# A change to a kernel

A Trainium2 kernel in Tile for eight cores. Each change is traced through the code before it is run; then its result is given, and at the end why.

## The inputs

From the reference program:

~~~python
kernel_name = 'mk_seq_preln_d2_jaxref_r4_616591'
~~~

The reference program's inputs, by name, type and shape, before any split over the cores:

~~~text
L0_attn_x: bfloat16 [4, 512, 1024]
L0_ffn_W_base: bfloat16 [1024, 1024]
L0_ffn_b_base: bfloat16 [1024]
L0_ffn_W_gate: bfloat16 [8, 1024]
L0_ffn_A: bfloat16 [8, 16, 1024]
L0_ffn_B: bfloat16 [8, 1024, 16]
L1_attn_wq_a: bfloat16 [256, 1024]
L1_attn_q_a_ln_w: bfloat16 [256]
L1_attn_wq_b: bfloat16 [4096, 256]
L1_attn_wkv_a: bfloat16 [128, 1024]
L1_attn_kv_a_ln_w: bfloat16 [64]
L1_attn_wkv_b: bfloat16 [6144, 64]
L1_attn_wo: bfloat16 [1024, 4096]
L1_ffn_W: bfloat16 [1024, 1024]
L1_ffn_b: bfloat16 [1024]
L1_ffn_A: bfloat16 [8, 16, 1024]
L1_ffn_B: bfloat16 [8, 1024, 16]
L1_ffn_router_W: bfloat16 [8, 1024]
L1_ffn_router_b: bfloat16 [8]
~~~

## The kernel

This version passes the check below. Parts that the changes do not touch are left out, as marked.

~~~python
import math
import ml_dtypes
import numpy as np
import concourse.bass as bass
from concourse import mybir
BF = mybir.dt.bfloat16
FH = mybir.dt.float16
F32 = mybir.dt.float32
I32 = mybir.dt.int32
# ... lines 10 to 16 stand in the diff
def input_shard_spec():
    return {
        "L0_ffn_W_base": (W8, None),
        "L0_ffn_W_gate": (None, W8),
        "L0_ffn_A": (None, None, W8),
        "L0_ffn_B": (None, W8, None),
        "L1_attn_wq_a": (None, W8),
        "L1_attn_wkv_a": (None, W8),
        "L1_attn_wq_b": (W8, None),
        "L1_attn_wkv_b": (W8, None),
        "L1_attn_wo": (None, W8),
        "L1_ffn_W": (W8, None),
        "L1_ffn_A": (None, None, W8),
        "L1_ffn_B": (None, W8, None),
        "L1_ffn_router_W": (None, W8),
    }
def _rope_tables():
    dim, base, factor = 64, 10000.0, 128.0
    def corr(r):
        return dim * math.log(2048 / (r * 2 * math.pi)) / (2 * math.log(base))
    low = max(math.floor(corr(32.0)), 0)
    high = min(math.ceil(corr(1.0)), dim - 1)
    hi = high + 0.001 if low == high else float(high)
    ramp = np.clip((np.arange(dim // 2, dtype=np.float32) - low) / (hi - low), 0.0, 1.0)
    keep = 1.0 - ramp
    extra = 1.0 / base ** (np.arange(0, dim, 2, dtype=np.float32) / dim)
    inv = extra / factor * (1.0 - keep) + extra * keep
    fr = np.outer(np.arange(512, dtype=np.float32), inv)
    emb = np.concatenate([fr, fr], -1)
    return np.cos(emb).astype(np.float32), np.sin(emb).astype(np.float32)
def _tables():
# ... lines 48 to 50 left out
    for k, (n, m) in enumerate(pairs):
# ... lines 52 to 64 left out
    m64 = np.zeros((128, 4, 16), np.float32)
    par = np.zeros((128, 128), np.float32)
    for i in range(128):
        h, q = i // 16, i % 16
        m64[i, h // 2, q] = 1.0
        par[i, (h % 2) * 64:(h % 2) * 64 + 64] = 1.0
    ch = np.concatenate([np.eye(128), m64.reshape(128, 64), par], 1).astype(np.float16)
# ... lines 72 to 81 left out
    pf = np.zeros((8, 128, 386), np.float32)
    mk = np.zeros((8, 128, 128), np.float32)
    q = p % 16
    for r in range(8):
        pos = np.tile(8 * np.arange(64) + r, 2)
        pf[r, :64, 0:128] = 1.0
        pf[r, 64:, 0:128] = cos[pos].T
        pf[r, :64, 128:256] = sin[pos].T
        pf[r, 64:, 128:256] = sin[pos].T
        pf[r, :, 256:320] = cos[pos]
        pf[r, :, 320:384] = sin[pos]
        inr = ((pos >= 179) & (pos < 511)).astype(np.float32) / 332.0
        for n2 in range(2):
            pf[r, n2 * 64:(n2 + 1) * 64, 384 + n2] = inr[:64]
        for rk in range(8):
            for ck in range(16):
                bad = (ck > q) | ((ck == q) & (rk > r))
                mk[r, :, rk * 16 + ck] = np.where(bad, 1e30, 0.0)
    return cb, ch, cf, pf, mk.astype(ml_dtypes.bfloat16)
def kernel(tc, ins, outs):
    nc = tc.nc
    out = outs[0]
    pid = nc.partition_id()
    cb_np, ch_np, cf_np, pf_np, mk_np = _tables()
    cb_d, ch_d, cf_d = nc.inline_tensor(cb_np, "tab_cb"), nc.inline_tensor(ch_np, "tab_ch"), nc.inline_tensor(cf_np, "tab_cf")
    pf_d, mk_d = nc.inline_tensor(pf_np, "tab_pf"), nc.inline_tensor(mk_np, "tab_mk")
    V, S, G, T = nc.vector, nc.scalar, nc.gpsimd, nc.tensor
    def bc(ap, shape):
        return ap.to_broadcast(shape)
# ... lines 111 to 121 stand in the diff
        w0 = kp.tile([128, 8, 1288], BF, name="w0")
        qa = kp.tile([128, 8, 448], BF, name="qa")
        wq = kp.tile([128, 8, 2, 768], FH, name="wq")
        wov = kp.tile([128, 8, 2, 1024], FH, name="wov")
        w1 = kp.tile([128, 8, 1288], BF, name="w1")
        kall = kp.tile([128, 2, 8, 128], FH, name="kall")
        rall = kp.tile([2, 2, 8, 8], F32, name="rall")
        e16 = kp.tile([128, 8192], BF, name="e16")
        won = e16[:, 0:4096].rearrange("p (b v) -> p b v", b=8)
        woT = e16[:, 4096:8192].rearrange("p (h d) -> p h d", h=4)
        yall = [e16[:].rearrange("p (r d) -> p r d", r=8),
                wq[:].rearrange("p r a f -> p (r a f)")[:, 0:8192].bitcast(BF).rearrange("p (r d) -> p r d", r=8)]
        kp2 = gr[:].bitcast(FH).rearrange("p (t a k) -> p t a k", t=2, a=8)
        oT = w0[:].rearrange("p r f -> p (r f)")[:, 0:4096].bitcast(FH).rearrange("p (t h k) -> p t h k", t=2, h=16)
        cb = kp.tile([128, 960], BF, name="cb")
        ch = kp.tile([128, 320], FH, name="ch")
        cf = kp.tile([128, 162], F32, name="cf")
        pf = kp.tile([128, 386], F32, name="pf")
        mk = kp.tile([128, 128], BF, name="mk")
        x = kp.tile([128, 2, 1024], F32, name="x")
        idb, pmx, selg = cb[:, 0:128], cb[:, 128:320], cb[:, 320:960].rearrange("p (k c) -> p k c", k=10)
        idh, m64, par = ch[:, 0:128], ch[:, 128:192], ch[:, 192:320]
# ... lines 144 to 150 stand in the diff
            for src_, dst_, cst in ((y, z, 3.0), (z, dst, 12.0)):
                V.tensor_tensor(a, v, src_, op=ALU.mult)
                V.tensor_tensor(a, a, src_, op=ALU.mult)
                V.scalar_tensor_tensor(dst_, a, cst, src_, op0=ALU.subtract, op1=ALU.mult)
        with tc.collective(replica_groups=GROUP, sems=13,
                           shared_outs=[t[:] for t in (gr, w0, qa, wq, wov, w1, kall, rall, e16)]) as cc:
            sems = list(cc.sems)
            def bcast(k, dst, src, pat):
                inc = cc.remote_dma_broadcast_einops(dst, src, remote_sem=sems[k], repeat=pat)
                cc.wait_inc(sems[k], inc, acquire=[dst])
            xA = c4(BF, 2048, "xA")[:].rearrange("p (n l) -> p n l", n=4)
            xB = c4(BF, 2048, "xB")[:].rearrange("p (t l) -> p t l", t=2)
            xv = ins["L0_attn_x"].rearrange("b (c r) l -> r c b l", r=8)[bass.ds(pid, 1)].rearrange("o c b l -> (o c) b l")
            for lh in range(2):
                nc.sync.dma_start(out=xA[lh * 64:(lh + 1) * 64], in_=xv[:, :, lh * 512:(lh + 1) * 512])
            nc.scalar.dma_start(out=cf[:], in_=cf_d[:, :])
            nc.scalar.dma_start(out=ch[:], in_=ch_d[:, :])
            nc.scalar.dma_start(out=cb[:], in_=cb_d[:, :])
            n0 = c4(BF, 1664, "n0")
            n1 = c4(BF, 1536, "n1")
            n2_ = c4(BF, 2048, "n2")
            W0n, A0n, B0n, qan, kan = n0[:, 0:1024], n0[:, 1024:1152], n0[:, 1152:1280], n0[:, 1280:1536], n0[:, 1536:1664]
            W1n, A1n, B1n, gn = n1[:, 0:1024], n1[:, 1024:1152], n1[:, 1152:1280], n1[0:8, 1280:1536]
            qbn, qrhs, wvn = n2_[:, 0:1024], n2_[:, 1024:1792], n2_[:, 1792:2048]
            qan, gn = qan.rearrange("p (b d) -> p b d", b=2), gn.rearrange("p (b d) -> p b d", b=2)
            qbn, qrhs, wvn = qbn.rearrange("p (h d) -> p h d", h=4), qrhs.rearrange("p (h d) -> p h d", h=4), wvn.rearrange("p (h d) -> p h d", h=4)
            nc.sync.dma_start(out=W0n, in_=ins["L0_ffn_W_base"][:, :])
            nc.sync.dma_start(out=A0n, in_=ins["L0_ffn_A"].rearrange("e r d -> (e r) d"))
            nc.scalar.dma_start(out=B0n.rearrange("p (e r) -> p e r", e=8), in_=ins["L0_ffn_B"].rearrange("e o r -> o e r"))
# ... lines 180 to 182 left out
            for k in range(2):
                nc.sync.dma_start(out=xB[k * 64:(k + 1) * 64], in_=xvt[:, k])
# ... lines 185 to 187 left out
            G.memset(qrhs, 0.0)
            wkvb = ins["L1_attn_wkv_b"].rearrange("(h p) d -> p h d", p=192)
            nc.sync.dma_start(out=qrhs[0:64, :, 0:64], in_=wkvb[0:64])
            nc.sync.dma_start(out=wvn, in_=wkvb[64:192])
            qw16 = kp.tile([128, 2], BF, name="qw16")
            nc.sync.dma_start(out=qw16[:], in_=ins["L1_attn_q_a_ln_w"].rearrange("(b p) -> p b", p=128))
            nc.sync.dma_start(out=won, in_=ins["L1_attn_wo"].rearrange("(b p) v -> p b v", p=128))
            bia = kp.tile([1, 2, 1024], BF, name="bia")
            nc.sync.dma_start(out=bia[:, 0], in_=ins["L0_ffn_b_base"][:].unsqueeze(0))
            nc.sync.dma_start(out=bia[:, 1], in_=ins["L1_ffn_b"][:].unsqueeze(0))
            nc.sync.dma_start(out=pf[:], in_=pf_d[bass.ds(pid, 1)].rearrange("o p f -> (o p) f"))
            nc.sync.dma_start(out=mk[:], in_=mk_d[bass.ds(pid, 1)].rearrange("o p f -> (o p) f"))
            kw16 = kp.tile([128, 64], BF, name="kw16")
            nc.sync.dma_start(out=kw16[:], in_=ins["L1_attn_kv_a_ln_w"][:].unsqueeze(0).to_broadcast([128, 64]))
            rb16 = kp.tile([2, 8], BF, name="rb16")
            nc.sync.dma_start(out=rb16[:], in_=ins["L1_ffn_router_b"][:].unsqueeze(0).to_broadcast([2, 8]))
# ... lines 204 to 206 left out
            ones = kp.tile([1, 128], BF, name="ones")
            G.memset(ones[:], 1.0)
            warm = kp.tile([1, 1], F32, name="warm")
            G.memset(warm[:], 0.0)
            S.activation(warm[:], warm[:], ACT.Exp)
            st = wk.tile([128, 4, 6], F32, name="st", bufs=1)
            mv = wk.tile([128, 4, 2], F32, name="mv", bufs=1)
            for n in range(4):
                V.bn_stats(st[:, n], xA[:, n])
                V.bn_aggr(mv[:, n], st[:, n])
            me = wk.tile([128, 4, 2], F32, name="me", bufs=1)
            V.tensor_copy(me[:, :, 0], mv[:, :, 0])
            V.tensor_tensor(me[:, :, 1], mv[:, :, 0], mv[:, :, 0], op=ALU.mult)
            V.tensor_tensor(me[:, :, 1], me[:, :, 1], mv[:, :, 1], op=ALU.add)
            pst = ps_o([128, 8])
            T.matmul(pst[:], pairm, me[:].rearrange("p n k -> p (n k)"), start=True, stop=True)
            mr = wk.tile([128, 4, 2], F32, name="mr", bufs=1)
            V.tensor_copy(mr[:], pst[:].rearrange("p (n k) -> p n k", k=2))
            m2 = wk.tile([128, 4], F32, name="m2", bufs=1)
            V.tensor_tensor(m2[:], mr[:, :, 0], mr[:, :, 0], op=ALU.mult)
            V.tensor_tensor(m2[:], mr[:, :, 1], m2[:], op=ALU.subtract)
            rsqrt(mr[:, :, 1], m2[:], 1e-5, 4)
            hA = c4(FH, 2048, "hA")[:].rearrange("p (n l) -> p n l", n=4)
            psg = ps_o([64, 512])
            k = 0
            for n in range(3, -1, -1):
                w = 4 - n
                V.tensor_scalar(hA[:, n], xA[:, n], mr[:, n, 0:1], mr[:, n, 1:2], op0=ALU.subtract, op1=ALU.mult)
                prod = c4(FH, 2048, "prod")[:].rearrange("p (j l) -> p j l", j=4)
                V.tensor_tensor(prod[:, 0:w], bc(hA[:, n:n + 1], [128, w, 512]), hA[:, n:4], op=ALU.mult)
                base = sum(4 - j for j in range(n))
                for j in range(w):
                    T.matmul(psg[:], selg[:, base + j], prod[:, j], start=(k == 0), stop=(k == 9))
                    k += 1
            gs = c4(F32, 1024, "gs")
            S.copy(gs[0:16, 0:512], psg[0:16])
            V.tensor_copy(gs[0:16, 512:1024], psg[32:48])
            bcast(0, gr[:], gs[0:16, :], "R p f -> S (R p) f")
            hT = c4(FH, 2048, "hT")[:].rearrange("p (a j n c) -> p a j n c", a=2, j=4, n=4)
            for j in range(4):
                pt = ps_a([128, 4, 2, 64], FH)
                for n in range(4):
                    T.transpose(pt[:, n].rearrange("p a c -> p (a c)"), hA[:, n, j * 128:(j + 1) * 128], idh)
                S.copy(hT[:, :, j].rearrange("p a n c -> p n a c"), pt[:])
            s1 = c4(BF, 1288, "s1")
            pt = ps_a([128, 1024], BF)
            for b in range(8):
                T.transpose(pt[:, b * 128:(b + 1) * 128], W0n[:, b * 128:(b + 1) * 128], idb)
            S.copy(s1[:, 0:1024], pt[:])
            pt = ps_a([128, 1024], BF)
            T.transpose(pt[:, 0:128], B0n, idb)
            T.transpose(pt[:, 128:256], A0n, idb)
            T.transpose(pt[:, 256:264], gn[:, 0], idb[0:8, 0:8])
            T.transpose(pt[:, 264:272], gn[:, 1], idb[0:8, 0:8])
            V.tensor_copy(s1[:, 1024:1288], pt[:, 0:264])
# ... lines 262 to 268 stand in the diff
            S.copy(s2[:, 0:256], pt[:, 0:256])
            pk = ps_a([128, 192], F32)
            T.matmul(pk[:], kan, pmx, start=True, stop=True)
            V.tensor_copy(s2[:, 256:448], pk[:])
            bcast(2, qa[:], s2[:], "R p f -> S p R f")
            qw = kp.tile([128, 2], F32, name="qw")
            V.tensor_scalar(qw[:], qw16[:], -SM_SCALE, None, op0=ALU.mult)
            s3 = c4(FH, 1536, "s3")[:].rearrange("p (a f) -> p a f", a=2)
# ... lines 277 to 288 stand in the diff
                for pr in range(2):
                    for hh in range(2):
                        h = pr * 2 + hh
                        pt = ps_a([128, 1024], BF)
# ... lines 293 to 304 stand in the diff
                for b in range(8):
                    T.transpose(pt[:, b * 128:(b + 1) * 128], W1n[:, b * 128:(b + 1) * 128], idb)
                S.copy(s5[:, 0:1024], pt[:])
                pt = ps_a([128, 1024], BF)
                T.transpose(pt[:, 0:128], B1n, idb)
                T.transpose(pt[:, 128:256], A1n, idb)
                V.tensor_copy(s5[:, 1024:1280], pt[:, 0:256])
            pg = ps_o([128, 8, 16])
            for b in range(8):
                T.matmul(pg[:, b], gr[:, b * 128:(b + 1) * 128], selr, start=True, stop=True)
            gv = pg[:].rearrange("p b (m n) -> p b n m", m=4)
            mx = wk.tile([128, 8, 4], F32, name="mx", bufs=1)
            V.tensor_reduce(mx[:], gv, axis=AX.X, op=ALU.max)
            e = wk.tile([128, 2, 8, 16], F32, name="e", bufs=1)
            em = lambda k: e[:, k].rearrange("p b (m n) -> p b m n", m=4)
            en = lambda k: e[:, k].rearrange("p b (m n) -> p b n m", m=4)
            V.tensor_tensor(em(0), pg[:].rearrange("p b (m n) -> p b m n", m=4), bc(mx[:].unsqueeze(2), [128, 8, 4, 4]), op=ALU.subtract)
            S.activation(e[:, 0], e[:, 0], ACT.Exp, scale=1.0 / math.sqrt(512.0))
            se = wk.tile([128, 8, 4], F32, name="se", bufs=1)
            V.tensor_reduce(se[:], en(0), axis=AX.X, op=ALU.add)
            V.reciprocal(se[:], se[:])
            V.tensor_tensor(em(1), em(0), bc(se[:].unsqueeze(2), [128, 8, 4, 4]), op=ALU.mult)
            V.tensor_scalar(e[:, 1, :, 0:16:5], e[:, 1, :, 0:16:5], 1.0, None, op0=ALU.add)
            P2 = wk.tile([128, 8, 16, 2], FH, name="P2", bufs=1)
            for d in range(2):
# ... lines 330 to 360 stand in the diff
                S.activation(h_[:, 512:1024], x[:, t, 512:1024], ACT.Identity, scale=mv_[:, 2:3], bias=mv_[:, 3:4])
                V.tensor_scalar(h_[:, 0:512], x[:, t, 0:512], mv_[:, 0:1], mv_[:, 2:3], op0=ALU.subtract, op1=ALU.mult)
                pt_ = ps_a([128, 8, 128], FH)
                for b_ in range(8):
                    T.transpose(pt_[:, b_], h_[:, b_ * 128:(b_ + 1) * 128], idh)
                V.tensor_copy(hT_[:, 0:4], pt_[:, 0:4])
                S.copy(hT_[:, 4:8], pt_[:, 4:8])
                return hT_
            def ffn0(t):
                h1 = layer_norm_T(t)
# ... lines 371 to 377 stand in the diff
                V.tensor_scalar(ge, lg0, m8[:, 1:2], None, op0=ALU.is_ge)
# ... lines 379 to 394 stand in the diff
                pt = ps_a([128, 128], FH)
# ... lines 396 to 418 stand in the diff
                S.activation(nat[:, 128:384], pl[:, 0:256], ACT.Copy, scale=ss[:, 3:4])
                lat = wk.tile([128, 3, 128], FH, name="lat")
                pt = ps_a([128, 3, 128], FH)
                for j in range(3):
                    T.transpose(pt[:, j], nat[:, j * 128:(j + 1) * 128], idh)
                V.tensor_copy(lat[:, 0], pt[:, 0])
                bcast(6 + t, kall[:, t], lat[:, 0], "R p f -> S p R f")
                S.copy(lat[:, 1:3], pt[:, 1:3])
                return lat[:, 1:3]
# ... lines 428 to 451 stand in the diff
                G.memset(ve[:, :, 128:192], 0.0)
                V.tensor_copy(kp2[:, t].rearrange("p a (r c) -> p a r c", r=8), kall[:, t].rearrange("p r (a c) -> p a r c", a=8))
                pv_ = ps_a([128, 8, 64], FH)
                for a in range(8):
# ... lines 456 to 551 stand in the diff
                    bcast(10, yall[0], y[:], "R p f -> S p R f")
                    for n in range(2):
                        nc.sync.dma_start(out=ov[0, n], in_=yall[0][n * 64:(n + 1) * 64])
                else:
                    for half in range(2):
                        hs = slice(half * 512, (half + 1) * 512)
                        bcast(11 + half, yall[1][:, :, hs], y[:, hs], "R p f -> S p R f")
                    for half in range(2):
                        hs = slice(half * 512, (half + 1) * 512)
# ... lines 561 to 589 stand in the diff
~~~

## The check

Each version is built for the chip and then run in the instruction-level simulator with its race detector on. The run must end, and the outputs must be finite and agree with the reference within bounds. A version can fail by a data race, a semaphore race, a deadlock, NaN or inf, wrong values, a read of memory that it has not written, or a refusal by the build. The simulator fills memory that was never written with NaN and refuses most reads of bytes that still belong to an earlier tile. Tile gives a tile its slot at its first write; tiles of one tag take their slots in the order in which the code first writes them, while other ready work may be reordered; a deadlock over slots is found when the kernel is built.

## Change 1, to the kernel above

~~~diff
--- before.py
+++ after.py
@@ -10,7 +10,7 @@
 ACT = mybir.ActivationFunctionType
 ALU = mybir.AluOpType
 AX = mybir.AxisListType
-C4 = 13
+C4 = 11
 GROUP = [list(range(8))]
 SM_SCALE = 128 ** -0.5 * (0.1 * math.log(128.0) + 1.0) ** 2
 W8 = ("core_a", "core_b", "hbm")
@@ -111,11 +111,13 @@
     with tc.sbuf_pool(name="keep", bufs=1) as kp, tc.psum_pool(name="ps", bufs=2) as ps, \
             tc.sbuf_pool(name="wk", bufs=2) as wk:
         def ps_s():
-            return ps.tile([128, 1024], F32, name="s", tag="s")
+            return ps.tile([128, 512], F32, name="s", tag="s", bufs=3)
         def ps_a(shape, dt):
             return ps.tile(shape, dt, name="a", tag="a")
         def ps_o(shape, dt=F32):
-            return ps.tile(shape, dt, name="o", tag="o")
+            return ps.tile(shape, dt, name="o", tag="o", bufs=1)
+        def ps_f(shape, dt=F32):
+            return ps.tile(shape, dt, name="f", tag="f", bufs=2)
         def c4(dt, cols, name):
             return wk.tile([128, cols], dt, name=name, tag="c4", bufs=C4)
         gr = kp.tile([128, 1024], F32, name="gr")
@@ -144,7 +146,7 @@
         selr, pairm, noti, id2 = cf[:, 0:16], cf[:, 16:144], cf[:, 144:160], cf[0:2, 160:162]
         cosq, sinq, cosk, sink, mwt = pf[:, 0:128], pf[:, 128:256], pf[:, 256:320], pf[:, 320:384], pf[:, 384:386]
         def rsqrt(dst, src, eps, k):
-            q_ = wk.tile([128, 4, 4], F32, name="rsq", bufs=3)
+            q_ = wk.tile([128, 4, 4], F32, name="rsq", bufs=6)
             v, y, a, z = (q_[:, j, 0:k] for j in range(4))
             V.tensor_scalar(v, src, eps, 256.0, op0=ALU.add, op1=ALU.mult)
             V.tensor_scalar(y.bitcast(I32), v.bitcast(I32), -0.5, 1597463007.0, op0=ALU.mult, op1=ALU.add)
@@ -262,7 +264,7 @@
             bcast(1, w0[:], s1[:, 0:1288], "R p f -> S p R f")
             s5 = c4(BF, 1288, "s5")
             V.tensor_copy(s5[:, 1280:1288], pt[:, 264:272])
-            s2 = c4(BF, 448, "s2")
+            s2 = wk.tile([128, 448], BF, name="s2", tag="pp", bufs=4)
             pt = ps_a([128, 1024], BF)
             for b in range(2):
                 T.transpose(pt[:, b * 128:(b + 1) * 128], qan[:, b], idb)
@@ -277,12 +279,13 @@
             for h in range(4):
                 G.tensor_copy(qrhs[64:128, h, 64:192], pmx[64:128, 64:192])
             for lb in range(2):
-                pq = ps_s()
+                pq, pr_ = ps_s(), ps_f([128, 256])
                 for h in range(4):
                     lw = qbn[:, h, lb * 128:(lb + 1) * 128]
                     T.matmul(pq[:, h * 128:(h + 1) * 128], lw, qrhs[:, h, 0:128], start=True, stop=True)
-                    T.matmul(pq[:, 512 + h * 64:576 + h * 64], lw, qrhs[:, h, 128:192], start=True, stop=True)
-                S.activation(s3[:, lb], pq[:, 0:768], ACT.Copy, scale=qw[:, lb:lb + 1])
+                    T.matmul(pr_[:, h * 64:64 + h * 64], lw, qrhs[:, h, 128:192], start=True, stop=True)
+                S.activation(s3[:, lb, 0:512], pq[:], ACT.Copy, scale=qw[:, lb:lb + 1])
+                V.tensor_scalar(s3[:, lb, 512:768], pr_[:], qw[:, lb:lb + 1], None, op0=ALU.mult)
             bcast(3, wq[:], s3, "R p a f -> S p R a f")
             def prep_wov():
                 s4 = c4(FH, 2048, "s4")[:].rearrange("p (a f) -> p a f", a=2)
@@ -293,12 +296,12 @@
                         for b in range(8):
                             T.transpose(pt[:, b * 128:(b + 1) * 128], won[:, b, h * 128:(h + 1) * 128], idb)
                         (V.tensor_copy if h % 2 else S.copy)(woT[:, h], pt[:])
-                    po = ps_s()
-                    for hh in range(2):
-                        for half in range(2):
-                            T.matmul(po[hh * 64:(hh + 1) * 64, half * 512:(half + 1) * 512], wvn[:, pr * 2 + hh],
+                    for half in range(2):
+                        po = ps_f([128, 512])
+                        for hh in range(2):
+                            T.matmul(po[hh * 64:(hh + 1) * 64, :], wvn[:, pr * 2 + hh],
                                      woT[:, pr * 2 + hh, half * 512:(half + 1) * 512], start=True, stop=True)
-                    S.copy(s4[:, pr], po[:])
+                        S.copy(s4[:, pr, half * 512:(half + 1) * 512], po[:])
                 return s4
             def prep_w1():
                 pt = ps_a([128, 1024], BF)
@@ -330,31 +333,30 @@
                 V.tensor_copy(P2[:, :, :, d], e[:, 1])
             hTv = hT.rearrange("p a j n c -> p (a j) n c")
             for b2 in range(2):
-                pm_ = ps_s()
-                pv = pm_[:].rearrange("p (t b l) -> p t b l", t=2, b=4)
+                pm_ = [ps_s(), ps_s()]
                 for t in range(2):
-                    T.matmul(pm_[:, t * 512:(t + 1) * 512], idb, xB[:, t, b2 * 512:(b2 + 1) * 512], start=True, stop=False, skip_group_check=True)
+                    T.matmul(pm_[t][:], idb, xB[:, t, b2 * 512:(b2 + 1) * 512], start=True, stop=False, skip_group_check=True)
                 for bb in range(4):
                     b = b2 * 4 + bb
-                    tmp = c4(FH, 1024, "tmp")
+                    tmp = wk.tile([128, 1024], FH, name="tmp", tag="pp", bufs=4)
                     V.tensor_tensor(tmp[:].rearrange("p (m n c d) -> p (m n) c d", m=4, n=4, d=2).rearrange("p (m n) c d -> p m n (c d)", m=4).rearrange("p m n (c d) -> p m n c d", d=2),
                                     bc(P2[:, b].rearrange("p (m n) d -> p m n d", m=4).unsqueeze(3), [128, 4, 4, 32, 2]),
                                     bc(hTv[:, b].unsqueeze(2), [128, 4, 4, 64]).rearrange("p m n (c d) -> p m n c d", d=2), op=ALU.mult)
                     tv = tmp[:].rearrange("p (m t k) -> p m t k", m=4, t=2)
                     for t in range(2):
                         for m in range(4):
-                            T.matmul(pv[:, t, bb], tv[:, m, t], idh, start=False, stop=(m == 3), skip_group_check=True)
+                            T.matmul(pm_[t][:, bb * 128:(bb + 1) * 128], tv[:, m, t], idh, start=False, stop=(m == 3), skip_group_check=True)
                 for t in range(2):
-                    S.copy(x[:, t, b2 * 512:(b2 + 1) * 512], pm_[:, t * 512:(t + 1) * 512])
+                    S.copy(x[:, t, b2 * 512:(b2 + 1) * 512], pm_[t][:])
             s4 = prep_wov()
             bcast(4, wov[:], s4, "R p a f -> S p R a f")
             def layer_norm_T(t):
                 lt = c4(FH, 2048, "lnh")
                 h_, hT_ = lt[:, 0:1024], lt[:, 1024:2048].rearrange("p (b k) -> p b k", b=8)
-                s_ = wk.tile([128, 2, 6], F32, name="lnst")
+                s_ = wk.tile([128, 2, 6], F32, name="lnst", bufs=4)
                 for k_ in range(2):
                     V.bn_stats(s_[:, k_], x[:, t, k_ * 512:(k_ + 1) * 512])
-                mv_ = wk.tile([128, 4], F32, name="lnmv")
+                mv_ = wk.tile([128, 4], F32, name="lnmv", bufs=4)
                 V.bn_aggr(mv_[:, 0:2], s_[:])
                 rsqrt(mv_[:, 2:3], mv_[:, 1:2], 1e-5, 1)
                 V.scalar_tensor_tensor(mv_[:, 3:4], mv_[:, 0:1], -1.0, mv_[:, 2:3], op0=ALU.mult, op1=ALU.mult)
@@ -371,7 +373,7 @@
                 pl = ps_a([128, 136], F32)
                 for b in range(8):
                     T.matmul(pl[:], h1[:, b], w0[:, b, 1152:1288], start=(b == 0), stop=(b == 7))
-                lg = wk.tile([128, 4, 8], F32, name="lg")
+                lg = wk.tile([128, 4, 8], F32, name="lg", bufs=4)
                 lg0, m8, ge, rw = (lg[:, j] for j in range(4))
                 V.tensor_copy(lg0, pl[:, 128:136])
                 V.max(m8, lg0)
@@ -379,16 +381,16 @@
                 V.tensor_scalar(lg0, lg0, m8[:, 0:1], None, op0=ALU.subtract)
                 S.activation(lg0, lg0, ACT.Exp)
                 V.tensor_tensor(rw, lg0, ge, op=ALU.mult)
-                sm = wk.tile([128, 1], F32, name="sm")
+                sm = wk.tile([128, 1], F32, name="sm", bufs=4)
                 V.tensor_reduce(sm[:], rw, axis=AX.X, op=ALU.add)
                 V.reciprocal(sm[:], sm[:])
                 V.tensor_scalar(rw, rw, sm[:], None, op0=ALU.mult)
                 tw = wk.tile([128, 2, 128], FH, name="tw")
                 V.tensor_tensor(tw[:, 0].rearrange("p (e r) -> p e r", e=8), pl[:, 0:128].rearrange("p (e r) -> p e r", e=8),
                                 bc(rw.unsqueeze(2), [128, 8, 16]), op=ALU.mult)
-                pf_ = ps_s()
+                pf_ = [ps_s(), ps_s()]
                 for half in range(2):
-                    o_ = pf_[:, half * 512:(half + 1) * 512]
+                    o_ = pf_[half][:]
                     for b in range(8):
                         T.matmul(o_, h1[:, b], w0[:, half * 4:half * 4 + 4, b * 128:(b + 1) * 128], start=(b == 0), stop=False)
                     T.matmul(o_, ones[:], bia[:, 0, half * 512:(half + 1) * 512], start=False, stop=False)
@@ -396,23 +398,23 @@
                 T.transpose(pt[:], tw[:, 0], idh)
                 S.copy(tw[:, 1], pt[:])
                 for half in range(2):
-                    T.matmul(pf_[:, half * 512:(half + 1) * 512], tw[:, 1], w0[:, half * 4:half * 4 + 4, 1024:1152], start=False, stop=True)
+                    T.matmul(pf_[half][:], tw[:, 1], w0[:, half * 4:half * 4 + 4, 1024:1152], start=False, stop=True)
                 for half in range(2):
                     hs = slice(half * 512, (half + 1) * 512)
-                    V.tensor_tensor(x[:, t, hs], pf_[:, hs], x[:, t, hs], op=ALU.add)
+                    V.tensor_tensor(x[:, t, hs], pf_[half][:], x[:, t, hs], op=ALU.add)
             def latents(t):
                 h2 = layer_norm_T(t)
-                pl = ps_o([128, 448])
+                pl = ps_f([128, 448])
                 for b in range(8):
                     T.matmul(pl[:], h2[:, b], qa[:, b], start=(b == 0), stop=(b == 7))
                 ss = wk.tile([128, 4], F32, name="ss")
                 sj = wk.tile([128, 256], FH, name="sj", bufs=1)
                 S.activation(sj[:, 0:64], pl[:, 256:320], ACT.Square, scale=1.0 / 8, accum_out=ss[:, 0:1])
                 S.activation(sj[:], pl[:, 0:256], ACT.Square, scale=1.0 / 16, accum_out=ss[:, 1:2])
-                k1 = wk.tile([128, 2, 64], F32, name="k1")
+                k1 = wk.tile([128, 2, 64], F32, name="k1", bufs=1)
                 V.tensor_tensor(k1[:, 0], pl[:, 320:384], cosk, op=ALU.mult)
                 V.tensor_tensor(k1[:, 1], pl[:, 384:448], sink, op=ALU.mult)
-                nat = wk.tile([128, 384], FH, name="nat")
+                nat = wk.tile([128, 384], FH, name="nat", bufs=1)
                 V.tensor_tensor(nat[:, 64:128], k1[:, 0], k1[:, 1], op=ALU.add)
                 rsqrt(ss[:, 2:4], ss[:, 0:2], 1e-6, 2)
                 V.scalar_tensor_tensor(nat[:, 0:64], pl[:, 256:320], ss[:, 2:3], kw16[:], op0=ALU.mult, op1=ALU.mult)
@@ -428,24 +430,33 @@
             def queries(t, hg, ql):
                 qt = c4(FH, 2048, "qt")
                 q = qt[:, 0:1024].rearrange("p (a h q) -> p h a q", a=8, h=8)
-                for rr in range(2):
-                    R = hg * 2 + rr
-                    pq = ps_s()
+                t2 = qt[:, 1024:1536]
+                v = lambda ap, n: ap.rearrange("p (h a q) -> p h a q", h=n, a=8)
+                b4 = lambda ap, n: bc(ap.rearrange("p (a q) -> p a q", a=8).unsqueeze(1), [128, n, 8, 16])
+                hold = {}
+                def main_pe(rr):
+                    pq = hold[rr] = ps_f([128, 512])
                     for h in range(4):
                         for lb in range(2):
-                            T.matmul(pq[:, h * 128:(h + 1) * 128], wq[:, R, lb, h * 128:(h + 1) * 128], ql[:, lb], start=(lb == 0), stop=(lb == 1))
-                    for k in range(2):
+                            T.matmul(pq[:, h * 128:(h + 1) * 128], wq[:, hg * 2 + rr, lb, h * 128:(h + 1) * 128], ql[:, lb], start=(lb == 0), stop=(lb == 1))
+                def main_v(rr):
+                    V.tensor_tensor(q[:, rr * 4:rr * 4 + 4], v(hold[rr][:], 4), b4(cosq, 4), op=ALU.mult)
+                def rot_pe():
+                    pq = hold[2] = ps_f([128, 512])
+                    for k in range(4):
                         for lb in range(2):
-                            T.matmul(pq[:, 512 + k * 128:640 + k * 128], wq[:, R, lb, 512 + k * 128:640 + k * 128], ql[:, lb], start=(lb == 0), stop=(lb == 1))
-                    v = lambda ap, n: ap.rearrange("p (h a q) -> p h a q", h=n, a=8)
-                    b4 = lambda ap, n: bc(ap.rearrange("p (a q) -> p a q", a=8).unsqueeze(1), [128, n, 8, 16])
-                    V.tensor_tensor(q[:, rr * 4:rr * 4 + 4], v(pq[:, 0:512], 4), b4(cosq, 4), op=ALU.mult)
-                    t2 = qt[:, 1024 + rr * 256:1280 + rr * 256]
-                    V.tensor_tensor(v(t2, 2), v(pq[:, 512:768], 2), b4(sinq, 2), op=ALU.mult)
+                            T.matmul(pq[:, k * 128:(k + 1) * 128], wq[:, hg * 2 + k // 2, lb, 512 + k % 2 * 128:640 + k % 2 * 128], ql[:, lb], start=(lb == 0), stop=(lb == 1))
+                def rot_v():
+                    V.tensor_tensor(v(t2, 4), v(hold[2][:], 4), b4(sinq, 4), op=ALU.mult)
+                def add(rr):
                     for k in range(2):
                         dst = q[64:128, rr * 4 + k:rr * 4 + 4:2]
-                        (G if k else V).tensor_tensor(dst, dst, v(t2[k * 64:(k + 1) * 64], 2), op=ALU.add)
-                return qt[:, 0:1024].rearrange("p (a k) -> p a k", a=8)
+                        (G if k else V).tensor_tensor(dst, dst, v(t2[k * 64:(k + 1) * 64, rr * 256:(rr + 1) * 256], 2), op=ALU.add)
+                chunks = [[lambda: rot_pe()],
+                          [lambda: main_pe(0), lambda: rot_v()],
+                          [lambda: main_pe(1), lambda: main_v(0), lambda: add(0)],
+                          [lambda: main_v(1), lambda: add(1)]]
+                return qt[:, 0:1024].rearrange("p (a k) -> p a k", a=8), chunks
             def values(t):
                 ve = c4(FH, 1536, "veo")[:].rearrange("p (a f) -> p a f", a=8)
                 G.memset(ve[:, :, 0:64], 0.0)
@@ -456,96 +467,143 @@
                     T.transpose(pv_[:, a], kp2[0:64, t, a], idh[0:64, 0:64])
                 V.tensor_copy(ve[:, :, 64:128], pv_[:])
                 return ve
-            cnt = [0]
-            def attend(t, hg, q, ve):
-                po = ps_o([128, 2, 4, 4, 16])
-                rs = wk.tile([128, 2, 4], F32, name="rs", bufs=3)
+            class Unit:
+                pass
+            blocks = [(t, hg) for t in range(2) for hg in range(4)]
+            units = []
+            for t, hg in blocks:
                 for i in range(4):
-                    w = 128 * (i + 1)
-                    sc = ps_s()
-                    sv = sc[:].rearrange("p (n k) -> p n k", n=2)
                     for n in range(2):
-                        T.matmul(sv[:, n, 0:w], q[:, n * 4 + i], kp2[:, t, n * 4:n * 4 + i + 1].rearrange("p a k -> p (a k)"),
-                                 start=True, stop=False, skip_group_check=True)
-                        T.matmul(sv[:, n, w - 128:w], idb, mk[:], start=False, stop=True, skip_group_check=True)
-                    mn = wk.tile([128, 2], F32, name="mn", bufs=3)
-                    V.tensor_reduce(mn[:], sv[:, :, 0:w], axis=AX.X, op=ALU.min)
-                    pp = c4(FH, 2048, "pp")
-                    P = pp[:, 0:1024].rearrange("p (n k) -> p n k", n=2)
-                    PT = pp[:, 1024:2048].rearrange("p (j n k) -> p j n k", j=4, n=2)
-                    for n in range(2):
-                        S.activation(P[:, n, 0:w], sv[:, n, 0:w], ACT.Exp, scale=-1.0, bias=mn[:, n:n + 1], accum_out=rs[:, n, i:i + 1])
-                    pt = ps_a([128, 4, 2, 128], FH)
-                    for j in range(i + 1):
-                        for n in range(2):
-                            T.transpose(pt[:, j, n], P[:, n, j * 128:(j + 1) * 128], idh)
-                    cnt[0] += 1
-                    (S.copy if cnt[0] % 4 == 0 else V.tensor_copy)(PT[:, 0:i + 1], pt[:, 0:i + 1])
-                    pe = PT.rearrange("p j n (h e q) -> p j n e h q", e=2, q=16)
-                    for n in range(2):
-                        for j in range(i + 1):
-                            T.matmul(po[:, n, i], ve[:, n * 4 + j, 64:192], pe[:, j, n, 0], start=(j == 0), stop=False, skip_group_check=True)
-                            T.matmul(po[:, n, i], ve[:, n * 4 + j, 0:128], pe[:, j, n, 1], start=False, stop=(j == i), skip_group_check=True)
-                V.reciprocal(rs[:], rs[:])
-                nb = c4(FH, 2048, "nb")
-                rm = nb[:, 0:512]
-                G.tensor_tensor(rm.rearrange("p (a k) -> p a k", a=8), bc(m64.unsqueeze(1), [128, 8, 64]),
-                                bc(rs[:].rearrange("p n i -> p (n i)").unsqueeze(2), [128, 8, 64]), op=ALU.mult)
-                pn = ps_a([128, 512], F32)
-                T.matmul(pn[:], par, rm, start=True, stop=True)
-                bs = nb[:, 1024:2048].bitcast(F32)
-                S.copy(bs, pn[:])
-                V.tensor_tensor(oT[:, t, hg * 4:hg * 4 + 4].rearrange("p h (a q) -> p a h q", a=8), po[:].rearrange("p n i h q -> p (n i) h q"),
-                                bs.rearrange("p (a h q) -> p a h q", a=8, h=4), op=ALU.mult)
+                        u = Unit()
+                        u.t, u.hg, u.i, u.n, u.w, u.k = t, hg, i, n, 128 * (i + 1), len(units)
+                        units.append(u)
+            Q, VE, PO, RS = {}, {}, {}, {}
+            def st_S(u):
+                u.s = ps_s()
+                T.matmul(u.s[:, 0:u.w], Q[u.t, u.hg][:, u.n * 4 + u.i], kp2[:, u.t, u.n * 4:u.n * 4 + u.i + 1].rearrange("p a k -> p (a k)"),
+                         start=True, stop=False, skip_group_check=True)
+                T.matmul(u.s[:, u.w - 128:u.w], idb, mk[:], start=False, stop=True, skip_group_check=True)
+            def st_M(u):
+                u.mn = wk.tile([128, 1], F32, name="mn", bufs=4)
+                V.tensor_reduce(u.mn[:], u.s[:, 0:u.w], axis=AX.X, op=ALU.min)
+            def st_E(u):
+                if u.i == 0 and u.n == 0:
+                    RS[u.t, u.hg] = wk.tile([128, 2, 4], F32, name="rs", bufs=3)
+                u.pp = wk.tile([128, 2, 512], FH, name="pp", tag="pp", bufs=4)
+                S.activation(u.pp[:, 0, 0:u.w], u.s[:, 0:u.w], ACT.Exp, scale=-1.0, bias=u.mn[:], accum_out=RS[u.t, u.hg][:, u.n, u.i:u.i + 1])
+            def st_X(u):
+                u.pt = ps_a([128, 4, 128], FH)
+                for j in range(u.i + 1):
+                    T.transpose(u.pt[:, j], u.pp[:, 0, j * 128:(j + 1) * 128], idh)
+            def st_C(u):
+                (V.tensor_copy if u.k % 4 == 3 else S.copy)(u.pp[:, 1, 0:u.w], u.pt[:, 0:u.i + 1].rearrange("p j k -> p (j k)"))
+            def st_O(u):
+                if u.i == 0 and u.n == 0:
+                    PO[u.t, u.hg] = ps_o([128, 2, 4, 4, 16])
+                po = PO[u.t, u.hg]
+                pe = u.pp[:, 1].rearrange("p (j h e q) -> p j e h q", j=4, e=2, q=16)
+                for j in range(u.i + 1):
+                    T.matmul(po[:, u.n, u.i], VE[u.t][:, u.n * 4 + j, 64:192], pe[:, j, 0], start=(j == 0), stop=False, skip_group_check=True)
+                    T.matmul(po[:, u.n, u.i], VE[u.t][:, u.n * 4 + j, 0:128], pe[:, j, 1], start=False, stop=(j == u.i), skip_group_check=True)
+            def finish(t, hg):
+                rs, hold = RS[t, hg], {}
+                def a():
+                    nb = hold["nb"] = c4(FH, 2048, "nb")
+                    V.reciprocal(rs[:], rs[:])
+                    G.tensor_tensor(nb[:, 0:512].rearrange("p (a k) -> p a k", a=8), bc(m64.unsqueeze(1), [128, 8, 64]),
+                                    bc(rs[:].rearrange("p n i -> p (n i)").unsqueeze(2), [128, 8, 64]), op=ALU.mult)
+                    S.copy(nb[:, 1024:2048].bitcast(F32), PO[t, hg][:].rearrange("p n i h q -> p (n i h q)"))
+                def b():
+                    pn = hold["pn"] = ps_a([128, 512], F32)
+                    T.matmul(pn[:], par, hold["nb"][:, 0:512], start=True, stop=True)
+                def c():
+                    V.tensor_tensor(oT[:, t, hg * 4:hg * 4 + 4].rearrange("p h (a q) -> p a h q", a=8),
+                                    hold["nb"][:, 1024:2048].bitcast(F32).rearrange("p (a h q) -> p a h q", a=8, h=4),
+                                    hold["pn"][:].rearrange("p (a h q) -> p a h q", a=8, h=4), op=ALU.mult)
+                return a, b, c
             def project(t, p0, p1):
                 for half in range(2):
                     hs = slice(half * 512, (half + 1) * 512)
-                    pw = ps_o([128, 512])
-                    for pr in range(p0, p1):
-                        T.matmul(pw[:], oT[:, t, pr], wov[:, pr // 2, pr % 2, hs], start=(pr == p0), stop=(pr == p1 - 1))
+                    pw = ps_f([128, 512])
+                    for g in range(p0, p1, 4):
+                        for pr in range(g, g + 4):
+                            T.matmul(pw[:], oT[:, t, pr], wov[:, pr // 2, pr % 2, hs], start=(pr == p0), stop=(pr == p1 - 1))
+                        yield
                     V.tensor_tensor(x[:, t, hs], pw[:], x[:, t, hs], op=ALU.add)
-            def ffn1_route(t):
-                h3 = layer_norm_T(t)
-                pl = ps_a([128, 8], F32)
+                    yield
+            def ffn1(t):
+                lt = c4(FH, 2048, "lnh")
+                h_, h3 = lt[:, 0:1024], lt[:, 1024:2048].rearrange("p (b k) -> p b k", b=8)
+                s_ = wk.tile([128, 2, 6], F32, name="lnst", bufs=4)
+                for k_ in range(2):
+                    V.bn_stats(s_[:, k_], x[:, t, k_ * 512:(k_ + 1) * 512])
+                mv_ = wk.tile([128, 4], F32, name="lnmv", bufs=4)
+                V.bn_aggr(mv_[:, 0:2], s_[:])
+                yield
+                rsqrt(mv_[:, 2:3], mv_[:, 1:2], 1e-5, 1)
+                V.scalar_tensor_tensor(mv_[:, 3:4], mv_[:, 0:1], -1.0, mv_[:, 2:3], op0=ALU.mult, op1=ALU.mult)
+                yield
+                S.activation(h_[:, 512:1024], x[:, t, 512:1024], ACT.Identity, scale=mv_[:, 2:3], bias=mv_[:, 3:4])
+                V.tensor_scalar(h_[:, 0:512], x[:, t, 0:512], mv_[:, 0:1], mv_[:, 2:3], op0=ALU.subtract, op1=ALU.mult)
+                yield
+                pt_ = ps_f([128, 8, 128], FH)
+                for b_ in range(8):
+                    T.transpose(pt_[:, b_], h_[:, b_ * 128:(b_ + 1) * 128], idh)
+                yield
+                V.tensor_copy(h3[:, 0:4], pt_[:, 0:4])
+                S.copy(h3[:, 4:8], pt_[:, 4:8])
+                yield
+                pl = ps_f([128, 8])
                 for b in range(8):
                     T.matmul(pl[:], h3[:, b], w1[:, b, 1280:1288], start=(b == 0), stop=(b == 7))
+                yield
                 lg3 = wk.tile([128, 8], F32, name="lg3")
                 V.tensor_copy(lg3[:], pl[:])
-                pr_ = ps_a([2, 8], F32)
+                pr_ = ps_f([2, 8])
                 T.matmul(pr_[:], mwt, lg3[:], start=True, stop=True)
                 rsd = wk.tile([2, 8], F32, name="rsd")
                 V.tensor_copy(rsd[:], pr_[:])
                 bcast(8 + t, rall[:, t], rsd[:], "R p f -> S p R f")
-                return h3
-            def ffn1(t, h3):
-                ptt = ps_a([128, 128], F32)
+                yield
+                ptt = ps_f([128, 128])
                 for b in range(8):
                     T.matmul(ptt[:], w1[:, b, 1152:1280], h3[:, b], start=(b == 0), stop=(b == 7))
+                tS = wk.tile([128, 128], F32, name="tS", bufs=1)
+                S.copy(tS[:], ptt[:])
+                yield
+                oo = []
+                for half in range(2):
+                    o_ = ps_f([128, 512])
+                    oo.append(o_)
+                    T.matmul(o_[:], ones[:], bia[:, 1, half * 512:(half + 1) * 512], start=True, stop=False)
+                    for b in range(8):
+                        T.matmul(o_[:], h3[:, b], w1[:, half * 4:half * 4 + 4, b * 128:(b + 1) * 128], start=False, stop=False)
+                        if b % 4 == 3:
+                            yield
                 rl = wk.tile([2, 10], F32, name="rl")
                 V.tensor_reduce(rl[:, 0:8], rall[:, t].rearrange("p r e -> p e r"), axis=AX.X, op=ALU.add)
                 V.tensor_tensor(rl[:, 0:8], rl[:, 0:8], rb16[:], op=ALU.add)
                 V.tensor_reduce(rl[:, 8:9], rl[:, 0:8], axis=AX.X, op=ALU.max)
                 V.tensor_scalar(rl[:, 0:8], rl[:, 0:8], rl[:, 8:9], None, op0=ALU.subtract)
+                yield
                 S.activation(rl[:, 0:8], rl[:, 0:8], ACT.Exp, accum_out=rl[:, 9:10])
                 V.reciprocal(rl[:, 9:10], rl[:, 9:10])
                 rx = wk.tile([2, 8, 16], F32, name="rx")
                 V.tensor_scalar(rx[:], bc(rl[:, 0:8].unsqueeze(2), [2, 8, 16]), rl[:, 9:10], 2.0, op0=ALU.mult, op1=ALU.mult)
                 prw = ps_a([128, 2], F32)
                 T.matmul(prw[:], rx[:].rearrange("p e r -> p (e r)"), id2, start=True, stop=True)
+                yield
                 rwt = wk.tile([128, 2], F32, name="rwt")
                 V.tensor_copy(rwt[:], prw[:])
                 tT = wk.tile([128, 2, 64], FH, name="tT")
-                V.tensor_tensor(tT[:], ptt[:].rearrange("p (n c) -> p n c", n=2), bc(rwt[:].unsqueeze(2), [128, 2, 64]), op=ALU.mult)
+                V.tensor_tensor(tT[:], tS[:].rearrange("p (n c) -> p n c", n=2), bc(rwt[:].unsqueeze(2), [128, 2, 64]), op=ALU.mult)
+                yield
                 y = c4(BF, 1024, "y")
                 for half in range(2):
                     hs = slice(half * 512, (half + 1) * 512)
-                    o_ = ps_o([128, 512])
-                    for b in range(8):
-                        T.matmul(o_[:], h3[:, b], w1[:, half * 4:half * 4 + 4, b * 128:(b + 1) * 128], start=(b == 0), stop=False)
-                    T.matmul(o_[:], ones[:], bia[:, 1, hs], start=False, stop=False)
-                    T.matmul(o_[:], tT[:].rearrange("p n c -> p (n c)"), w1[:, half * 4:half * 4 + 4, 1024:1152], start=False, stop=True)
-                    V.tensor_tensor(y[:, hs], o_[:], x[:, t, hs], op=ALU.add)
-                return y
+                    T.matmul(oo[half][:], tT[:].rearrange("p n c -> p (n c)"), w1[:, half * 4:half * 4 + 4, 1024:1152], start=False, stop=True)
+                    V.tensor_tensor(y[:, hs], oo[half][:], x[:, t, hs], op=ALU.add)
+                store(t, y)
             ov = out.rearrange("(t n) (c r) d -> t n c r d", n=2, r=8)
             def store(t, y):
                 if t == 0:
@@ -561,29 +619,54 @@
                         for n in range(2):
                             nc.sync.dma_start(out=ov[1, n, :, :, hs], in_=yall[1][n * 64:(n + 1) * 64, :, hs])
             ffn0(0)
-            ql0 = latents(0)
+            ql = [latents(0)]
             ffn0(1)
-            ql1 = latents(1)
+            ql.append(latents(1))
             prep_w1()
             bcast(5, w1[:], s5[:, 0:1288], "R p f -> S p R f")
-            ql = [ql0, ql1]
-            steps = [(t, hg) for t in range(2) for hg in range(4)]
-            q = {(0, 0): queries(0, 0, ql0)}
-            ve = {0: values(0)}
-            for k, (t, hg) in enumerate(steps):
-                if k + 1 < 8:
-                    q[steps[k + 1]] = queries(*steps[k + 1], ql[steps[k + 1][0]])
-                if steps[k] == (0, 2):
-                    ve[1] = values(1)
-                attend(t, hg, q[(t, hg)], ve[t])
-                if steps[k] == (1, 0):
-                    project(0, 0, 16)
-                    h30 = ffn1_route(0)
-                if steps[k] == (1, 1):
-                    y0 = ffn1(0, h30)
-                    store(0, y0)
-                if steps[k] == (1, 2):
-                    project(1, 0, 12)
-            project(1, 12, 16)
-            h31 = ffn1_route(1)
-            store(1, ffn1(1, h31))
+            ET = mybir.EngineType
+            with tc.manual_schedule(engines={ET.PE, ET.Activation, ET.DVE, ET.Pool}):
+                Q[0, 0], ch_ = queries(0, 0, ql[0])
+                for c_ in ch_:
+                    for f in c_:
+                        f()
+                VE[0] = values(0)
+                work = {k: [] for k in range(80)}
+                for b, (t, hg) in enumerate(blocks[1:]):
+                    nxt, ch_ = None, None
+                    def start(t=t, hg=hg, b=b):
+                        Q[t, hg], ch2 = queries(t, hg, ql[t])
+                        for j, c_ in enumerate(ch2):
+                            work[b * 8 + 2 + j] += c_
+                    work[b * 8 + 1].append(start)
+                work[20].append(lambda: VE.__setitem__(1, values(1)))
+                def chain():
+                    yield from project(0, 0, 16)
+                    yield from ffn1(0)
+                gen = chain()
+                for k in range(34, 64):
+                    work[k].append(lambda: next(gen, None))
+                for k in range(-2, 64 + 4):
+                    if 0 <= k + 2 < 64:
+                        st_S(units[k + 2])
+                        st_M(units[k + 2])
+                    if 0 <= k + 1 < 64:
+                        st_E(units[k + 1])
+                    if 0 <= k < 64:
+                        st_X(units[k])
+                        st_C(units[k])
+                    if 0 <= k - 1 < 64:
+                        st_O(units[k - 1])
+                        if (k - 1) % 8 == 7:
+                            a, b, c = finish(*blocks[(k - 1) // 8])
+                            a()
+                            work[k + 1].append(b)
+                            work[k + 2].append(c)
+                    for f in work.get(k, []):
+                        f()
+                for _ in gen:
+                    pass
+                for _ in project(1, 0, 16):
+                    pass
+                for _ in ffn1(1):
+                    pass
~~~

### Trace

1. Hunks in order.
 - C4 goes 13 to 11.
 - PSUM: `s` becomes [128,512] F32 with 3 bufs, `o` 1 buf, `a` stays at 2, and a new tag `f` has 2.
 - `rsq` goes to 6 bufs.
 - `s2` and `tmp` move to a new wk tag `pp`, 4 bufs of 2 KiB.
 - The wq prep is split over `pq`/`pr_`; `prep_wov` uses `ps_f` per half.
 - The mixer's `pm_` and ffn0's `pf_` become lists of two `s` tiles; latents uses `ps_f`; `k1`, `nat` drop to 1 buf.
 - `queries` is cut into chunks.
 - `attend` becomes 64 units with stages S, M, E, X, C, O plus `finish`.
 - `project` and `ffn1` become generators.
 - The driver is a software pipeline inside `tc.manual_schedule`.

2. PSUM space. Each tile is at most 2 KiB per partition: 512 F32, 1024 BF, or 8*128 FH. Banks are 3 (s) + 2 (a) + 1 (o) + 2 (f) = 8, which is what the chip has.

3. SBUF space. c4 loses 2*4 KiB = 8 KiB; `pp` adds 4*2 KiB = 8 KiB. The small tiles: rsq +192 B, lnst about +128, lnmv +64, lg +256, sm +64, mn about +32, tS +512, against k1 -512 and nat -768. The sum is about zero or below, so the growth question ends here.

4. Preparation. `pr_[:, h * 64:64 + h * 64]` fills 256 columns that go to `s3[:, lb, 512:768]`, the same columns as before. VectorE has one PSUM input and an SBUF scalar there, which is legal. In `prep_wov` the two `hh` matmuls write partitions 0-63 and 64-127, which are separate quadrants, so one `start=True` does not clear the other's bits. `pm_[t]` starts a whole bank through idb and then accumulates, one bank per t. Two `s` tiles of three are live; the next b2 gets its second slot once `S.copy` has read one.

5. Tag `o` with one buffer. pst, psg and pg are each read out before the next is written. PO of a block is first written by `st_O` of unit 8m at k=8m+1. The previous PO is last read by the `S.copy` in `a()` at k=8m. ACT reaches that copy without needing the later PE work.

6. Unit pipeline, first trips. k=-2: S(0), M(0). k=-1: S(1), M(1), E(0). k=0: S(2), M(2), E(1), X(0), C(0). k=1: S(3) needs the `s` slot of unit 0, read last by E(0) at k=-1. `pp` of unit u lives from E at u-1 to O at u+1; unit u+4 is written at u+3. `mn` has four slots. The transposed half is read only for j <= i, just what C wrote through `0:u.w`. Nothing unwritten is read.

7. Accumulation in PO. Each unit owns 64 columns and finishes its group before the next `start=True`. The Trainium skill's PSUM page says such a start clears bits over the bank, not data. Closed groups keep their values.

8. Does `queries` keep its arithmetic? `512 + k % 2 * 128` parses as 512 + (k%2)*128, with R = hg*2 + k//2. Rotary product k lands in t2 columns k*128, and `add(rr)` takes `rr * 256:(rr + 1) * 256`. That equals the earlier pairing. `add` for k=0 on VectorE has SBUF inputs starting at partitions 64 and 0, in different quadrants. The skill's VectorE page warns of a hang with a later instruction; Tile makes the later ones wait, and no `tile_critical` is printed.

9. Timing of query chunks. Block b+1 starts at k=8b+1, with chunks at 8b+2..8b+5. Its first S runs at k=8b+6, so Q exists. For b=6 the chunks are at 50..53. VE[1] is made at k=20 and first used at k=33.

10. Generator steps from k=34. project half 0: 34..37 matmuls, 38 add; half 1: 39..42, 43 add. ffn1: 44 stats, 45 rsqrt, 46 h_, 47 transposes, 48 copies, 49 pl, 50 pr_ and bcast 8, 51 ptt/tS, 52-53 oo[0], 54-55 oo[1], 56 rl, 57 prw, 58 tT, 59 y and store. Block 3's `c` is in work[34] behind the static `next(gen)`, but step 34 reads only oT heads 0..3, and heads 12..15 are read at 37. Good.

11. Can the two `f` slots close a cycle? At k=34 pw and rot are held. At k=35 `main_pe(0)` waits on PE for rot to be freed by `rot_v`, written after it but on DVE. DVE's predecessors, M(37) included, need only PE work issued before `main_pe(0)`. So DVE runs on and frees the slot. k=36 is the same with `main_v(0)`.
 At k=52 oo[0] takes rot's slot and main0 holds the other; `main_pe(1)` waits for `main_v(0)`, reachable again on DVE. At k=54 oo[1] takes main1's slot, freed by `main_v(1)` at 53. From 54 to 59 both slots are oo's; does any query ask then? The last chunk was at 53, and the chain's prw uses tag `a`. No cycle.

12. Tag `a` around k=57. prw and then pn (`b` of block 6) take both slots. X(58) on PE stands before the `rwt` copy and `c` in code. Would DVE be stuck on C(58)? 58 % 4 is 2, so C(58) is on ACT. DVE passes M(60), whose S(60) precedes X(58) on PE, and reaches the `rwt` copy, which frees prw. In other blocks pn is held over k=8m+10, also an ACT copy, with a second slot free. This waits but ends.

13. That conclusion needs each engine's order to be kept separately. The call names a set of engines, which suits that reading.

14. c4 with 11. Early: xA, xB, n0, n1, n2, hA, four prod, gs make 11; hT waits for a prod or xA, freed by work already issued. In the loop: two or three qt, two veo, one or two nb, lnh and y stay below 11.

15. finish. `nb` columns 1024:2048 as F32 hold PO; `c()` reads one SBUF and one PSUM input, legal. The (a h q) view matches (n i h q). work[65] and work[66] exist and the loop runs to 67, so the last `c` precedes `project(1, 0, 16)`.

16. Remote buffers. yall[0] overlays won/woT: a peer's store follows its receipt of this core's rall, which depends on wov and hence on the reads of woT. yall[1] overlays wq; rall[1] depends on all queries. Each semaphore index 0..12 is still used once. Names such as `b`, rebound by `a, b, c = finish`, are bound earlier in `start` by default argument.

17. Weighing. No fault follows from the printed lines. The riskiest access is `main_pe(1)` at k=52 and X(58) at k=58, waiting for slots freed by later-written lines; `main_v(0)` and the `rwt` copy on DVE close them. The remaining danger is a slot deadlock if the builder took one global order. The forecast is a pass.

Verdict before the run: it passes the check (chance of passing: 77 in 100).

### Result

The version passed the check.

## Why change 1 passed

A near version deadlocked:

~~~text
concourse.bass_interp.DeadlockException: Deadlock detected!
Tile f_2252 (needed by I-2253, InstMatmult from kernel.py::518) is waiting for a slot of tag 'f' (without tag= or offset=, a tile's tag is its name) of pool 'ps' (bufs=2); all of that tag's slots are held by f_2112, f_2174.
If the tiles on a line above must be live at the same time, raise bufs= for their tag or give some of them another tag.
Core 0, ins I-2255, InstMatmult from kernel.py::483 deadlocked waiting for instruction I-2253, InstMatmult from kernel.py::518 to start in instruction I-2255
[cut]
~~~

From that version to this one:

~~~diff
--- before.py
+++ after.py
@@ -515,5 +515,5 @@
                     S.copy(nb[:, 1024:2048].bitcast(F32), PO[t, hg][:].rearrange("p n i h q -> p (n i h q)"))
                 def b():
-                    pn = hold["pn"] = ps_f([128, 512])
+                    pn = hold["pn"] = ps_a([128, 512], F32)
                     T.matmul(pn[:], par, hold["nb"][:, 0:512], start=True, stop=True)
                 def c():
~~~

The tightest place is tag `f`, `bufs=2`, from k=54 to k=59. At k=52 and k=54 `ffn1(0)` first writes `oo[0]` and `oo[1]`. Both slots stay held until `V.tensor_tensor(y[:, hs], oo[half][:], ...)` at k=59, behind PE matmuls of that same step.

In between, block 6's `b()`, queued at k=56 by `work[k + 1].append(b)`, runs at k=57 and needs one more PSUM tile. The line `pn = hold["pn"] = ps_a([128, 512], F32)` takes it from tag `a`. Those slots are freed by the copies of X(56) and X(57) on ACT, which need no later PE work. `prw` uses `ps_a` too.

The near version took `pn` from `ps_f`. Its message says f_2252, needed by matmul I-2253 at line 518, waits while f_2112 and f_2174 hold both slots. By the hunk header, line 518 is `T.matmul(pn[:], par, ...)`, so f_2252 is `pn`. The message does not name the two holders, but by the count above they are the two `oo` tiles. The closing matmuls into `oo` come after `pn` in PE's order, so the slots can never be freed. I-2255, another matmul, waits for I-2253 to start.

The deciding rule comes from the message: a matmul waits for an earlier one to start, so PE keeps code order here. The deadlock arose while building, so that version gave no outputs to compare.

On a chip. No chip run of this version is shown, and a pass in the simulator leaves that open.

The trace in hindsight. The forecast was right. Steps 11 and 12 decided it: step 11 puts "From 54 to 59 both slots are oo's", and step 12 puts `prw` and `pn` of block 6 in tag `a` and follows X(58) to the `rwt` copy. Recounted: `oo` at k=52 to 55, `a()` of block 6 at 56, `b()` at 57, `c()` at 58, `y` at 59; all agree. Step 11 asked only about queries and `prw`, leaving `pn` to step 12. Step 13 rested on a guess about per-engine order; the pass shows that the build did not hold all engines to one code order, in which `main_pe(0)` at k=35 would have waited for the later-written `rot_v`, and the near message shows PE held in order.

To carry over. When a hand-ordered pipeline holds every slot of a PSUM tag across several steps, list each tile of that tag first written by the same engine inside that span. Any such tile placed before the matmuls that let the held slots go closes a cycle.
